# A change to a kernel

A Trainium2 kernel in raw Bass. Each change is traced through the code before it is run; then its result is given, and at the end why.

## The inputs

From the reference program:

~~~python
kernel_name = 'mk_metaformer_d1_conv_nchw256_r2_3c3033'
~~~

The reference program's inputs, by name, type and shape:

~~~text
x: float32 [1, 128, 40, 40]
L0_conv_w_qkv: float32 [384, 128]
L0_conv_b_qkv: float32 [384]
L0_conv_w_proj: float32 [128, 128]
L0_conv_b_proj: float32 [128]
L0_ffn_router_w: float32 [8, 128]
L0_ffn_w1: float32 [8, 128, 128]
L0_ffn_b1: float32 [8, 128]
L0_ffn_w2: float32 [8, 128, 128]
L0_ffn_b2: float32 [8, 128]
~~~

## The kernel

This version passes the check below. Parts that the changes do not touch are left out, as marked.

~~~python
from contextlib import ExitStack
import numpy as np
import concourse.bass as bass
from concourse import mybir
F32 = mybir.dt.float32
I32 = mybir.dt.int32
ALU = mybir.AluOpType
ACT = mybir.ActivationFunctionType
AX = mybir.AxisListType.X
C = 128
HEADS = 8
HC = C // HEADS
SZ = 40
L = SZ * SZ
K = 17
PAD = K // 2
K2 = K * K
PS = SZ + 2 * PAD
IMG = 3168
IMGP = PS + IMG
SLAB = (PS + 1) * K
NU = 9
FRONT, REAR = C - 1 - K, C - 1
GAP = REAR + FRONT
ZBUF = GAP + C * SLAB
NZK, NZV = 4, 4
SKEW = 1079
BIG = 1e30
Q = 400
NQ = L // Q
NB = 3
NC3 = 3 * C + K
KTW = NU * C + K
GW = 26
YP = SZ + 2 * 8 - 1
NCC = HC - 1
KH = SZ + 8
BOFF = 80
BW = 208
HB = C // 2
TKW = 216
NSPLIT = 4
KIMX = PS * (PS + 1)
NX = SZ + NCC - 1
GX = NX * (PS + 1)
GX0 = 21
XC = 4
NXC = SZ // XC
XE = XC * SZ
GROUPS = ((0, 4), (4, 8), (8, 12), (12, 15))
GIMG = (SZ - 1) * PS + SZ + NCC
TW = 32
NTW = C // TW
TS = TW // HC
NPS = TS + 1
PW, PL = 34, 8
PN = PL + PW * SZ + 4
NR = 23
E8 = 8
TT = 100
NT = L // TT
CT = Q // TT
PHASES = ((0,), (1,), (2, 3))
VGROUPS = 4
VD = (3, 3, 2, 2)
VQ = 8 * NCC
NATB = (7, 6, 7, 7)
PERMB = (0, 1, 2, 2)
CENB = (0, 1, 2, 7)
RNB = (4, 5, 4, 5)
SMALL = ((4, 0, 32), (1, 416, 424), (2, 400, 408))
COMBB = (4, 4, 2, 7)
YB = 3
BYPE = 3
NLINK = 17
def lanes():
    s = C - 1 - np.arange(C)
    co = 97 * s % C
    assert ((K2 * co) % C == s).all()
    return s, co, K2 * co // C
def consts():
# ... lines 82 to 109 left out
    t["edge_y"] = np.stack([yy & (p % 8 == a)[:, None] for a in range(8)], 1)
    j = np.arange(NPS)[None, None] + TS * (p[:, None, None] // TW)
    yy = y[None, :, None]
    t["slot_o"] = (p[:, None, None] >= HC * (j - 1) + yy % HC) & (p[:, None, None] < HC * j + yy % HC)
    t["row_of"] = np.arange(NR)[None] == (p // 8 + p % 8)[:, None]
    t["head_of"] = head[:, None] == p[None] % 8
    t["unperm"] = (HC * (p % 8) + p // 8)[:, None] == p[None]
    t["perm"] = t["unperm"].T
    t["slot_of"] = (np.arange(56)[None] - 24) == head[:, None]
    t["iota"] = np.broadcast_to(np.arange(8) - 8, (C, 8))
    off, at, parts = 0, {}, []
    for n, a in t.items():
        a = np.asarray(a, np.float32).reshape(C, -1)
        at[n] = (off, a.shape[1])
        off += a.shape[1]
        parts.append(a)
    return at, np.ascontiguousarray(np.concatenate(parts, 1))
CAT, CTAB = consts()
def touched_tile(u, i):
    top = 8 * u + TS * i + NPS - 2
    ys = [y for y in range(SZ) if 8 * u + TS * i - GW <= y + y // HC <= top]
    return (ys[0], ys[-1] + 1) if ys else None
EDGES = [x for x in range(SZ) if not PAD <= x < SZ - PAD]
def inner(x):
    return PAD <= x < SZ - PAD
def inner_until(x):
    return sum(inner(i) for i in range(x + 1))
# ... lines 137 to 148 left out
def turns(x):
    olds = [x - 2, x - 1] if x >= 2 else [x - 1]
    if len(olds) == 2 and olds[0] // K == olds[1] // K:
        return [("turn2", olds[0] % K, olds[0] // K)]
    return [("turn1", o % K, o // K) for o in olds]
def program(nc, x_in, wq_t, wqr_t, wk_t, wv_t, wp_t, bq_rot, bq_n, bkv, bproj, rw_t, w1, b1_t, w2, b2, ctab, out):
    with ExitStack() as ctx:
        def sb(name, cols, dt=F32):
            return ctx.enter_context(nc.sbuf_tensor(name, [C, cols], dt))
        def sem(name):
            return ctx.enter_context(nc.semaphore(name))
        def dram(name, n):
            return nc.dram_tensor(name, [n], F32, kind="Internal")
        def v(t, off, *dims, parts=C, p0=0):
            pitch = t[:].ap[0][0]
            return bass.AP(t[:].tensor, t[:].offset + p0 * pitch + off, [[pitch, parts]] + [list(d) for d in dims])
        def dv(t, off, *dims):
            return bass.AP(t[:].tensor, off, [list(d) for d in dims])
        con = sb("con", CTAB.shape[1])
        def cv(name, *dims, off=0, parts=C):
            o, n = CAT[name]
            return v(con, o + off, *(dims or [(1, n)]), parts=parts)
        kimg, vimg = sb("kimg", IMGP), sb("vimg", IMGP)
        xt, xln = sb("xt", 3 * NCC * SZ), sb("xln", NCC * XE)
        qrot, sbd = sb("qrot", SZ * YP), sb("sbd", SZ * YP)
        ebs = sb("ebs", L + 2 * NU * C)
        ebd, skb = ebs[:, 0:L], ebs[:, L:L + 2 * NU * C]
        wide = sb("wide", L + NX * SZ)
        frot = wide[:, 0:L]
        tok = frot
        att = [v(kimg, L + k * Q, (1, Q)) for k in range(NQ)]
        fin = [v(vimg, L + k * Q, (1, Q)) for k in range(NQ)]
        rn = [v(qrot, k * Q, (1, Q)) for k in range(NQ)]
        lg = wide[:, L:2 * L]
        dkx = wide[:, L:L + NX * SZ]
        qn = frot
        qb = [xln]
        qy = ebd
        den, rt = sb("den", SZ * NB), sb("rt", SZ * NB)
        uv = [sb(f"uv{i}", SLAB) for i in range(2)]
        sk = [skb[:, i * NU * C:(i + 1) * NU * C] for i in range(2)]
        zt = sb("zt", 3 * NU * C)
        slabs = sb("slabs", 2 * NU * C + 2 * KTW + 4 * 8 * KH + 2 * 8 * KH)
# ... lines 192 to 203 left out
        prb = sb("prb", 2 * L)
        pr = [prb[:, i * L:(i + 1) * L] for i in range(2)]
        kh = [prb[:, i * KTW:(i + 1) * KTW] for i in range(2)]
        kx = prb[:, 0:KIMX]
# ... lines 208 to 227 left out
        ps = ctx.enter_context(nc.psum_tensor("ps", [C, 8 * 512], F32))
        def bank(b, *dims, off=0, parts=C, p0=0):
            return v(ps, 512 * b + off, *dims, parts=parts, p0=p0)
        kimd, vimd = dram("kimd", (C + 2 * HC + 1) * KIMX), dram("vimd", (C + 2 * HC) * IMGP)
        qd = dram("qd", C * L)
        zsl = dram("zsl", (NZK + NZV) * ZBUF + GAP)
        frd = dram("frd", 2 * C * L)
        combd = dram("combd", E8 * L)
        names = """x_in w_q w_kv w_late consts const_set zero_img zero_buf gaps_in
            mean_ready centred sq_ready var_ready std_ready rstd_ready rstd_spread normed
            k_ready v_ready k_copied v_copied qn_ready qn_copied qn_out
            bq_scaled qy_ready qy_copied qr_ready qr_copied
            kx_zero kx_copied kx_out vim_out vim_in dk_ready gv_ready qb_zero kmul kadd
            zslab zt_ready zt_copied
            qhalf_in slab_copied w_ready inj_ready kt_half kt_turned scores_done shifted exps pt_done mask_ready masked inner_out
            kh_zero kh_copied eb_red av_done o_used fd_ready
            late_mats rot_first rot_out eb_perm eb_out vprod vprod_late vused vused_late rden rexp_ready r_nat rn_out att_nat
            xb_ready cen_ready cen_sq cen_out cen_var cen_std cen_rstd rstd_wide tokens logit_ready route second
            comb_t comb_copied h_ready comb_out c_ready gelu_done weighted y_done y_evac s_ready out_sent""".split()
        S = {n: sem(n) for n in names}
        zstored = [sem(f"zstored{i}") for i in range(2)]
        zskewed = [sem(f"zskewed{i}") for i in range(2)]
        stored = [sem(f"stored{i}") for i in range(2)]
        skewv = [sem(f"skewv{i}") for i in range(2)]
        gk_in = [sem(f"gk_in{i}") for i in range(2)]
        q_in = [sem(f"q_in{i}") for i in range(2)]
# ... lines 254 to 256 left out
        ZORDER = (0, 1, 2, 3)
        RROWS = ((0, 16, 0), (9, 32, 16), (25, 40, 39))
        TURNED = []
# ... lines 260 to 265 left out
        def zt_bank(n, g):
            return 4 + (3 * n + g) % 4
        def zrow(b):
            return b * ZBUF + GAP
        def store_slab(eng, b, src, done):
            eng.dma_start(dv(zsl, zrow(b), (SLAB, C), (1, SLAB)), src[:]).then_inc(done, 16)
        def load_skewed(eng, b, dst, off, done):
            eng.dma_start(v(dst, off, (1, SKEW)),
                          dv(zsl, zrow(b) - FRONT, (SLAB + 1, C), (1, SKEW))).then_inc(done, 16)
        def images_out(eng, img, d, done):
            eng.dma_start(dv(d, 0, (IMGP, C), (1, IMGP)), img[:]).then_inc(done, 16)
            eng.dma_start(dv(d, C * IMGP, (IMGP, 2 * HC), (1, IMGP)), v(img, 0, (1, IMGP), parts=2 * HC)).then_inc(done, 16)
        def images_in(eng, d, before, own, done):
            n = 8 * NCC
            eng.dma_start(v(before, 0, (1, GIMG), parts=n),
                          dv(d, (2 * HC + 1) * IMGP + 17 * PS + K + 1 - HC, (IMGP + 1, NCC), (HC * IMGP, 8), (1, GIMG))
                          ).then_inc(done, 16)
            eng.dma_start(v(own, 0, (1, GIMG), parts=n),
                          dv(d, K + 1 - HC, (IMGP + 1, NCC), (HC * IMGP, 8), (1, GIMG))).then_inc(done, 16)
        def edges_in(eng, part):
            a, n = ((0, GX0), (GX0, NX - GX0))[part]
            for dst, row in zip(gk[part], (2 * HC + 1, 0)):
                eng.dma_start(v(dst, 0, (1, n * (PS + 1)), parts=8 * NCC),
                              dv(kimd, row * KIMX + (K + 1 - HC + a) * (PS + 1), (KIMX + PS + 1, NCC), (HC * KIMX, 8),
                                 (1, n * (PS + 1)))).then_inc(gk_in[part], 16)
        def live(cc):
            return 8 * (NCC - cc)
        def vgroup(k, j):
            return sum(VD[:k]) + j
        def vlate(k, j):
            return sum(VGROUPS - n for n in VD[:k]) + j - VD[k]
        def members(j):
            return len(range(j, NCC, VGROUPS))
        def late_buf(n):
            return L * (n & 1)
        def weight_slab(k, e):
            return v(slabs, e * Q, (1, Q))
        def tiles_of(p):
            return CT * PHASES[p][0], CT * len(PHASES[p])
        def rt_(p, i, *dims):
            n = tiles_of(p)[1]
            return v(lg, (0, 300, 600)[p] + i * n * 8, *(dims or [(8, n), (1, 8)]), parts=TT)
        def comb_t(k):
            return v(pm[k // 2], k % 2 * Q, (1, Q), parts=E8)
        def comb_at(k):
            p = min(k, 2)
            return (0, 300, 600)[p] + 8 * (CT * k - tiles_of(p)[0])
        def rows_of(k):
            todo = []
            for g, (a, z, o) in enumerate(RROWS):
                lo, hi = max(a, 10 * k), min(z, 10 * k + 10)
                if lo < hi:
                    todo.append((g, lo, hi, SZ * (o + lo - a)))
            return todo
        def bands(x):
            full, split = halves_of(x)
            todo = []
            for dst, b, tiles in ((0, 0, [t for t in range(NB * NTW) if not full[t]]),
                                  (0, 1, [t for t in range(NB * NTW) if full[t]]), (1, 2, split)):
                for o in range(2):
                    own = tiles[o::2]
                    if own:
                        todo.append((dst, split[0] if dst else 0, own[0], len(own), b))
            return todo
        def bands_until(x):
            return sum(len(bands(i)) for i in range(x + 1))
        mm = nc.tensor.matmul
        def up_bank(k, e):
            return (1, 0, 5)[(E8 * (k - 1) + e) % 3] if k else (0, 5)[e & 1]
        @block.sync
        def _(sp):
# ... lines 337 to 350 left out
            def zk_store(n):
                sp.wait_ge(S["zslab"], n + 1)
                store_slab(sp, ZORDER[n], uv[n & 1], zstored[n & 1])
            def zk_load(n):
                sp.wait_ge(zstored[n & 1], 16 * (n // 2 + 1))
                if n >= 2:
                    sp.wait_ge(S["zt_ready"], 3 * (n - 1))
                load_skewed(sp, ZORDER[n], sk[n & 1], K * ZORDER[n], zskewed[n & 1])
            def q_load(c, g):
                if c < 2:
                    sp.wait_ge(S["qb_zero"], 2)
                    sp.wait_ge(S["qn_out"], 16)
                else:
                    sp.wait_ge(S["kmul"], XC * (c - 1))
                for cc in range(*GROUPS[g]):
                    n = NCC - cc
                    sp.dma_start(v(qb[c & 1], cc * XE, (1, XE), parts=8 * n),
                                 dv(qd, cc * L + c * XE, (0, n), (HC * L, 8), (1, XE))).then_inc(q_in[c & 1], 16)
# ... lines 369 to 394 left out
            def store(x):
                sp.wait_ge(S["slab_copied"], x + 1)
                if x >= NZV:
                    sp.wait_ge(skewv[x & 1], 16 * ((x - NZV) // 2 + 1))
                store_slab(sp, NZK + x % NZV, uv[x & 1], stored[x & 1])
            def load(x):
                sp.wait_ge(stored[x & 1], 16 * (x // 2 + 1))
                if x < 2:
                    sp.wait_ge(S["dk_ready"], 2)
                else:
                    sp.wait_ge(S["av_done"], x - 1)
                load_skewed(sp, NZK + x % NZV, sv[x & 1], 0, skewv[x & 1])
# ... lines 407 to 426 left out
                if i == SZ - 3:
                    sp.wait_ge(S["kt_turned"], 36)
                    sp.wait_ge(S["vim_out"], 32)
                    sp.wait_ge(S["kmul"], SZ)
                    images_in(sp, vimd, gv, gv_own, S["vim_in"])
            sp.wait_ge(S["gv_ready"], 1)
            sp.dma_start(v(w1s, 0, (C, E8), (1, C)), w1.rearrange("e d f -> d e f")).then_inc(S["w_late"], 16)
            sp.dma_start(v(w2s, 0, (C, E8), (1, C)), w2.rearrange("e d f -> d e f")).then_inc(S["w_late"], 16)
            def turn_out(a, z, done):
                for i in range(2):
                    sp.dma_start(dv(frd, i * C * L + a * Q, (L, C), (1, (z - a) * Q)), frot[:, a * Q:z * Q]).then_inc(done, 16)
            def turn_in(k):
                for y0, y1 in TURNED[k]:
                    r0 = K * y0 % C
                    sp.dma_start(v(sbd, y0 * SZ, (SZ, y1 - y0), (1, SZ)),
                                 dv(frd, r0 * L + y0 * SZ, (L, C), (K * L + SZ, y1 - y0), (1, SZ))).then_inc(nat_in[k], 16)
            sp.wait_ge(S["fd_ready"], SZ)
            turn_out(0, 1, S["rot_first"])
            turn_out(1, NQ, S["rot_out"])
            sp.wait_ge(S["inj_ready"], SZ)
            sp.wait_ge(S["rot_first"], 32)
            turn_in(0)
            sp.wait_ge(S["rot_out"], 32)
            for k in range(1, NQ):
                turn_in(k)
            def result(k):
                sp.wait_ge(S["y_evac"], k + 1)
                sp.dma_start(out[:, k * Q:(k + 1) * Q], fin[k]).then_inc(S["out_sent"], 16)
            result(0)
            sp.wait_ge(S["comb_copied"], NQ)
            sp.dma_start(dv(combd, 0, (Q, E8), (1, Q)), comb_t(NQ - 1)).then_inc(S["comb_out"], 16)
            sp.wait_ge(S["comb_out"], 16)
            sp.wait_ge(S["vused_late"], vlate(NQ - 1, VGROUPS - 1) + 1)
            sp.dma_start(v(slabs, 0, (1, E8 * Q)), dv(combd, 0, (0, C), (1, E8 * Q))).then_inc(weights_in, 16)
            for k in range(1, NQ):
                result(k)
            sp.wait_ge(S["out_sent"], 16 * NQ)
        @block.gpsimd
        def _(pool):
            gp = nc.gpsimd
            gp.memset(pm[0][:], 0.0).then_inc(S["zero_buf"], 1)
            gp.memset(kimg[:], 0.0).then_inc(S["zero_img"], 1)
            gp.memset(vimg[:], 0.0).then_inc(S["zero_img"], 1)
            pool.wait_ge(S["x_in"], 16 * NQ)
            pool.dma_start(con[:], ctab).then_inc(S["consts"], 16)
            gp.memset(pm[1][:], 0.0).then_inc(S["zero_buf"], 1)
            for i in range(2):
                gp.memset(sk[i][:], 0.0).then_inc(S["zero_buf"], 1)
            for i in range(2):
                gp.memset(v(sv[i], SKEW, (1, NU * C - SKEW)), 0.0).then_inc(S["zero_buf"], 1)
                gp.memset(v(kt[i], NU * C, (1, K)), 0.0).then_inc(S["zero_buf"], 1)
            gp.memset(qrot[:], 0.0).then_inc(S["zero_buf"], 1)
            gp.memset(sbd[:], 0.0).then_inc(S["zero_buf"], 1)
            pool.wait_ge(S["var_ready"], 1)
            gp.memset(kx, 0.0).then_inc(S["kx_zero"], 1)
            pool.wait_ge(S["qy_ready"], NQ)
            for i in range(2):
                gp.memset(qb[i][:], 0.0).then_inc(S["qb_zero"], 1)
            def spread(x):
                if x >= 2:
                    pool.wait_ge(S["scores_done"], NB * (x - 1))
                for dst, d0, a, n, b in bands(x):
                    gp.tensor_tensor(v((wb, wsplit)[dst][x & 1], TW * (a - d0), (2 * TW, n), (8, 4), (1, 8)),
                                     cv("band", (8, n), (K, 4), (1, 8), off=BOFF - 7 + x + 4 * a - HB * b),
                                     v((qrot, qhalf)[(a + b) & 1], x * YP + 4 * a, (8, n), (1, 4), (1, 8)), ALU.mult
                                     ).then_inc(S["w_ready"], 1)
            def boundary(x):
                pool.wait_ge(S["kadd"], x + 1)
                gp.tensor_tensor(v(inj[x & 1], 0, (8, KH), (1, 8)), cv("hot_of", (0, KH), (1, 8)),
                                 v(sbd, x * YP, (1, KH), (1, 8)), ALU.mult).then_inc(S["inj_ready"], 1)
            def mask(x):
                n = EDGES.index(x)
                if n >= 2:
                    pool.wait_ge(S["masked"], EDGES[n - 2] + 1)
                gp.tensor_tensor(v(mx[n & 1], 0, (SZ, 6), (1, SZ)), cv("rm", (SZ, 6), (1, SZ)),
                                 cv("cm", (SZ, 6), (0, SZ), off=x), ALU.mult).then_inc(S["mask_ready"], 1)
            def boundary_mul(x):
                c, xi = divmod(x, XC)
                pool.wait_ge(q_in[c & 1], 16 * NCC * (c // 2 + 1))
                if x >= 3:
                    pool.wait_ge(S["kadd"], x - 2)
                pool.wait_ge(S["kmul"], x)
                n = 8 * NCC
                gp.tensor_tensor(v(kprod[x % 3], 0, (1, NCC), (NCC, SZ), parts=n),
                                 v(qb[c & 1], xi * SZ, (XE, NCC), (1, SZ), parts=n),
                                 v(dkx, x * SZ, (SZ, NCC), (1, SZ), parts=n), ALU.mult).then_inc(S["kmul"], 1)
            pool.wait_ge(S["consts"], 16)
            pool.wait_ge(S["qr_copied"], NQ)
# ... lines 515 to 523 left out
            for i in range(SZ + 2):
                if i >= 1 and i + 1 < SZ:
                    pool.wait_ge(S["kt_turned"], i + 1)
                if 2 <= i + 1 < SZ:
                    spread(i + 1)
                if 2 <= i < SZ and not inner(i):
                    mask(i)
                if i + 3 < SZ:
                    boundary_mul(i + 3)
                if 2 <= i + 1 < SZ:
                    boundary(i + 1)
                if i == SZ - 1:
                    pool.wait_ge(S["vim_in"], 32)
                    gp.tensor_tensor(v(gv, 0, (1, GIMG), parts=8 * NCC), v(gv, 0, (1, GIMG), parts=8 * NCC),
                                     v(gv_own, 0, (1, GIMG), parts=8 * NCC), ALU.subtract).then_inc(S["gv_ready"], 1)
            def rexp_rows(k):
                if k == 0:
                    pool.wait_ge(S["rden"], 1)
                    pool.wait_ge(S["pt_done"], SZ)
                for g, lo, hi, at in rows_of(k):
                    last = gp.tensor_tensor(v(rexp, at, (SZ, hi - lo), (1, SZ)), v(rt, g, (0, hi - lo), (NB, SZ)),
                                            cv("row_of", (1, hi - lo), (0, SZ), off=lo - (HC * g - 7)), ALU.mult)
                last.then_inc(S["rexp_ready"], 1)
            def late_product(k, j):
                n, m = vlate(k, j), members(j)
                pool.wait_ge(S["eb_out"], k + 1)
                if n == 0:
                    pool.wait_ge(S["av_done"], SZ)
                    pool.wait_ge(S["gv_ready"], 1)
                if n >= 2:
                    pool.wait_ge(S["vused_late"], n - 1)
                src = v(scn, 2 * Q + k * Q, (0, m), (SZ, 10), (1, SZ), parts=VQ)
                gp.tensor_tensor(v(slabs, late_buf(n), (Q, m), (SZ, 10), (1, SZ), parts=VQ), src,
                                 v(gv, j + 10 * k * PS, (VGROUPS, m), (PS, 10), (1, SZ), parts=VQ), ALU.mult
                                 ).then_inc(S["vprod_late"], 1)
            def start_sum(k):
                pool.wait_ge(S["tokens"], k + 1)
                gp.tensor_tensor(fin[k], xt[:, k * Q:(k + 1) * Q], xln[:, k * Q:(k + 1) * Q], ALU.add
                                 ).then_inc(S["s_ready"], 1)
# ... lines 563 to 570 left out
            for k in range(NQ):
                start_sum(k)
        def norm_scalar(act, n0, src, dst, eps):
            for k in range(NQ):
                act.wait_ge(S["centred"], n0 + k + 1)
                nc.scalar.activation(dst[:, k * Q:(k + 1) * Q], src[:, k * Q:(k + 1) * Q], ACT.Square
                                     ).then_inc(S["sq_ready"], 1)
            act.wait_ge(S["var_ready"], n0 // NQ + 1)
            nc.scalar.activation(v(stat, 0, (1, NT), parts=TT), bank(0, (1, NT), parts=TT), ACT.Sqrt,
                                 bias=epst[0:TT, eps:eps + 1]).then_inc(S["std_ready"], 1)
# ... lines 581 to 591 left out
            def image(dst, b, ready, copied):
                act.wait_ge(S["zero_img"], b + 1)
                for k in range(NQ):
                    act.wait_ge(S[ready], k + 1)
                    nc.scalar.activation(v(dst, (PAD + 1 + 10 * k) * PS + PAD, (PS, 10), (1, SZ)),
                                         bank(k, (SZ, 10), (1, SZ)), ACT.Identity,
                                         bias=bk2[:, b:b + 1]).then_inc(S[copied], 1)
            def slab_of(img, x, dst):
                return nc.scalar.activation(v(dst, 0, (K, PS + 1), (1, K)), v(img, x, (PS, PS + 1), (1, K)), ACT.Copy)
            def zslab(n):
                act.wait_ge(S["k_copied"], NQ)
                if n >= 2:
                    act.wait_ge(zstored[n & 1], 16 * (n // 2))
                slab_of(kimg, K * ZORDER[n], uv[n & 1]).then_inc(S["zslab"], 1)
            def slab(x):
                if x < 2:
                    act.wait_ge(zstored[x & 1], 32)
                else:
                    act.wait_ge(stored[x & 1], 16 * (x // 2))
                slab_of(vimg, x, uv[x & 1]).then_inc(S["slab_copied"], 1)
# ... lines 612 to 618 left out
            def zt_copy(n):
                for g in range(3):
                    act.wait_ge(S["zt_ready"], 3 * n + g + 1)
                    w = (4, 4, 1)[g] * C
                    if ZORDER[n]:
                        dst = [v(zt, (ZORDER[n] - 1) * NU * C + 4 * g * C, (1, w))]
                    else:
                        dst = [v(kt[i], 4 * g * C, (1, w)) for i in range(2)]
                    for d in dst:
                        last = nc.scalar.activation(d, bank(zt_bank(n, g), (1, w)), ACT.Copy)
                    last.then_inc(S["zt_copied"], 1)
            zt_copy(0)
            zt_copy(1)
            def half_blocks(x):
                if x == 0:
                    act.wait_ge(S["zt_copied"], 3)
                    act.wait_ge(S["kx_out"], 32)
                else:
                    act.wait_ge(S["kt_turned"], x)
                a, b = kh[x & 1], kt[x & 1]
                nc.scalar.activation(v(a, 0, (1, KTW), parts=HB), v(b, 0, (1, KTW), parts=HB, p0=HB), ACT.Copy
                                     ).then_inc(S["kh_copied"], 1)
                nc.scalar.activation(v(a, 0, (1, KTW - C), parts=HB, p0=HB), v(b, C, (1, KTW - C), parts=HB), ACT.Copy
                                     ).then_inc(S["kh_copied"], 1)
            def exps(x):
                if x >= 2:
                    act.wait_ge(S["pt_done"], x - 1)
                for g in range(NB):
                    act.wait_ge(S["shifted"], NB * x + g + 1)
                    a = g * NC3
                    nc.scalar.activation(v(ex[x & 1], a, (1, NC3)), v(scn, (x & 1) * NB * NC3 + a, (1, NC3)), ACT.Exp,
                                         scale=-1.0, bias=lowest[:, NB * (x & 1) + g:NB * (x & 1) + g + 1],
                                         accum_out=den[:, NB * x + g:NB * x + g + 1]).then_inc(S["exps"], 1)
            def inner_rows(x):
                if inner(x):
                    act.wait_ge(S["pt_done"], x + 1)
                    act.wait_ge(S["av_done"], x - 1)
                    nc.scalar.activation(v(pm[x & 1], PL + HC * PW + 1, (PW, HC), (8, 3), (1, 8)),
                                         bank(3, (8, HC), (512, 3), (1, 8), off=56 + 8 * HC), ACT.Copy
                                         ).then_inc(S["inner_out"], 1)
# ... lines 659 to 672 left out
            def copy_eb(k):
                act.wait_ge(S["eb_perm"], k + 1)
                nc.scalar.activation(v(scn, 2 * Q + k * Q, (1, Q)), bank(PERMB[k], (1, Q)), ACT.Copy
                                     ).then_inc(S["eb_out"], 1)
            def copy_rn(k):
                act.wait_ge(S["r_nat"], k + 1)
                nc.scalar.activation(rn[k], bank(RNB[k], (1, Q)), ACT.Copy).then_inc(S["rn_out"], 1)
            def centred(k):
                act.wait_ge(S["cen_ready"], k + 1)
                if k == 1:
                    act.wait_ge(S["cen_var"], 1)
                nc.scalar.activation(sq[k], bank(CENB[k], (1, Q)), ACT.Square).then_inc(S["cen_sq"], 1)
                nc.scalar.activation(cen[k], bank(CENB[k], (1, Q)), ACT.Copy).then_inc(S["cen_out"], 1)
            def deviation(p):
                t0, n = tiles_of(p)
                act.wait_ge(S["cen_var"], PHASES[p][-1] + 1)
                nc.scalar.activation(v(stat, t0, (1, n), parts=TT), bank(SMALL[p][0], (1, n), off=SMALL[p][1], parts=TT),
                                     ACT.Sqrt, bias=epst[0:TT, 1:2]).then_inc(S["cen_std"], 1)
            def second(p):
                act.wait_ge(S["route"], NLINK * p + 8)
                n = tiles_of(p)[1]
                nc.scalar.activation(rt_(p, 8, (1, n)), rt_(p, 7, (1, n)), ACT.Tanh, scale=-0.5).then_inc(S["second"], 1)
            def gelu(k, e):
                t = E8 * k + e
                act.wait_ge(S["h_ready"], t + 1)
                if k:
                    act.wait_ge(S["weighted"], t - (E8 - 1))
                nc.scalar.activation(hb[e], bank(up_bank(k, e), (1, Q)), ACT.Gelu, bias=b1s[:, e:e + 1]
                                     ).then_inc(S["gelu_done"], 1)
            def copy_comb(k):
                act.wait_ge(S["comb_t"], k + 1)
                nc.scalar.activation(comb_t(k), bank(COMBB[k], (1, Q), parts=E8), ACT.Copy
                                     ).then_inc(S["comb_copied"], 1)
# ... lines 706 to 747 left out
        def norm_tensor(pe, n0, src, waits, between=lambda: None):
# ... lines 749 to 769 left out
        def _(pe):
# ... lines 771 to 796 left out
            def zturn(n):
                pe.wait_ge(zskewed[n & 1], 16 * (n // 2 + 1))
                for g in range(3):
                    if 3 * n + g >= 4:
                        pe.wait_ge(S["zt_copied"], 3 * n + g - 3)
                    for i in range((4, 4, 1)[g]):
                        last = nc.tensor.transpose(bank(zt_bank(n, g), (1, C), off=i * C),
                                                   v(sk[n & 1], (4 * g + i) * C, (1, C)), cv("ident", (1, C)))
                    last.then_inc(S["zt_ready"], 1)
# ... lines 806 to 823 left out
                    def score(i, n, w, first):
                        b = NTW * g + i + n
                        mm(bank(g, (1, NC3), parts=TW, p0=TW * i), w, v((kt, kh)[b & 1][x & 1], b // 2 * C, (1, NC3)),
                           start=first, stop=False, skip_group_check=True)
                    def join(i):
                        t = NTW * g + i
                        return mm(bank(g, (1, C), parts=TW, p0=TW * i), v(inj[x & 1], t * TW, (1, TW)),
                                  cv("unperm", (1, C)), start=False, stop=True, skip_group_check=True)
# ... lines 832 to 857 left out
            def products(x):
                pe.wait_ge(S["masked"], x + 1)
                pe.wait_ge(skewv[x & 1], 16 * (x // 2 + 1))
                if x >= 1:
                    pe.wait_ge(S["o_used"], x)
                parts = [(u, i, *touched_tile(u, i)) for u in range(NU) for i in range(NTW) if touched_tile(u, i)]
                for u, i, a, z in parts:
# ... lines 865 to 871 left out
            def eb_rows(k):
                pe.wait_ge(S["eb_red"], SZ)
                pe.wait_ge(S["shifted"], NB * SZ)
                if k == 3:
                    pe.wait_ge(S["vprod"], vgroup(3, 0))
                for p in range(2):
                    last = mm(bank(PERMB[k], (1, Q)), cv("perm"), v(ebs, p * L + k * Q, (1, Q)), start=(p == 0), stop=(p == 1))
                last.then_inc(S["eb_perm"], 1)
            def rn_rows(k):
                pe.wait_ge(S["masked"], SZ)
                pe.wait_ge(S["rexp_ready"], k + 1)
                if k >= 2:
                    pe.wait_ge(S["rn_out"], k - 1)
                todo = rows_of(k)
                for n, (g, lo, hi, at) in enumerate(todo):
                    last = mm(bank(RNB[k], (1, SZ * (hi - lo)), off=SZ * (lo - 10 * k)), cv("head_of"),
                              v(rexp, at, (1, SZ * (hi - lo))), start=(n == 0), stop=(n == len(todo) - 1),
                              skip_group_check=True)
                last.then_inc(S["r_nat"], 1)
            def turned_back(k):
                if k < 2:
                    pe.wait_ge(S["masked"], SZ)
                    pe.wait_ge(S["o_used"], SZ)
                else:
                    pe.wait_ge(S["att_nat"], (1, 3)[k - 2])
                pe.wait_ge(nat_in[k], 16 * len(TURNED[k]))
                mm(bank(NATB[k], (1, Q)), cv("perm"), v(sbd, k * Q, (1, Q)), start=True, stop=False, skip_group_check=True)
            def vsum(k, j):
                late = j >= VD[k]
                if late:
                    n = vlate(k, j)
                    pe.wait_ge(S["vprod_late"], n + 1)
                else:
                    n = vgroup(k, j)
                    pe.wait_ge(S["vprod"], n + 1)
                for m in range(members(j)):
                    n8 = live(j + VGROUPS * m)
                    src = v(slabs, late_buf(n) + m * Q, (1, Q), parts=n8) if late else v(pr[n & 1], m * Q, (1, Q), parts=n8)
                    last = mm(bank(NATB[k], (1, Q), parts=TW, p0=TW * m), cv("slot_of", (1, TW), off=24 - 8 * j, parts=n8), src,
                              start=False, stop=(j + VGROUPS * (m + 1) >= HC - 1 and j >= 2), skip_group_check=True)
                last.then_inc(S["vused_late" if late else "vused"], 1)
            def x_part(k):
                pe.wait_ge(S["xb_ready"], 1)
                pe.wait_ge(S["late_mats"], 4)
                if k < 3:
                    pe.wait_ge(S["vprod"], (VD[0], VD[0] + VD[1], sum(VD))[k])
                else:
                    pe.wait_ge(S["att_nat"], NQ)
                mm(bank(CENB[k], (1, Q)), mmat[:], xt[:, k * Q:(k + 1) * Q], start=True, stop=False, skip_group_check=True)
            def att_part(k):
                pe.wait_ge(S["att_nat"], k + 1)
                mm(bank(CENB[k], (1, Q)), wpm[:], att[k], start=False, stop=True, skip_group_check=True
                   ).then_inc(S["cen_ready"], 1)
            def variance(k):
                p = min(k, 2)
                pe.wait_ge(S["cen_sq"], k + 1)
                if k:
                    pe.wait_ge(S["cen_out"], k + 1)
                else:
                    pe.wait_ge(S["rn_out"], 3)
                for i in range(CT):
                    last = mm(bank(SMALL[p][0], (1, 1), off=SMALL[p][1] + CT * k + i - tiles_of(p)[0], parts=TT),
                              sq[k][:, i * TT:(i + 1) * TT], mean_w[:, 0:1], start=True, stop=True, skip_group_check=True)
                last.then_inc(S["cen_var"], 1)
            def rstd_rows(k):
                pe.wait_ge(S["cen_rstd"], min(k, 2) + 1)
                pe.wait_ge(S["cen_out"], k + 1)
                for i in range(CT):
                    last = nc.tensor.transpose(bank(CENB[k], (1, TT), off=i * TT), v(stat, NT + CT * k + i, (0, C), parts=TT),
                                               cv("ident", (1, TT), parts=TT))
                last.then_inc(S["rstd_wide"], 1)
            def logits(k):
                p = min(k, 2)
                pe.wait_ge(S["cen_std"], p + 1)
                pe.wait_ge(S["cen_out"], k + 1)
                for i in range(CT):
                    last = mm(bank(SMALL[p][0], (1, 8), off=SMALL[p][2] + 8 * (CT * k + i - tiles_of(p)[0]), parts=TT),
                              cen[k][:, i * TT:(i + 1) * TT], rw[:], start=True, stop=True, skip_group_check=True)
                last.then_inc(S["logit_ready"], 1)
            def up(k, e):
                t = E8 * k + e
                pe.wait_ge(S["tokens"], k + 1)
                if k == 0 and e == 1:
                    pe.wait_ge(S["rn_out"], NQ)
                if k == 0 and e >= 2:
                    pe.wait_ge(S["gelu_done"], e - 1)
                if k == 1 and e == 0:
                    pe.wait_ge(S["weighted"], E8)
                if t > E8:
                    pe.wait_ge(S["gelu_done"], t - 2)
                mm(bank(up_bank(k, e), (1, Q)), v(w1s, e * C, (1, C)), v(xln, k * Q, (1, Q)),
                   start=True, stop=True).then_inc(S["h_ready"], 1)
# ... lines 964 to 978 left out
            def comb_rows(k):
                pe.wait_ge(S["route"], NLINK * (min(k, 2) + 1))
                if k == 1:
                    pe.wait_ge(S["weighted"], E8)
                if k >= 2:
                    pe.wait_ge(S["tokens"], k + 1)
                for i in range(CT):
                    last = nc.tensor.transpose(bank(COMBB[k], (1, TT), off=TT * i, parts=E8),
                                               v(lg, comb_at(k) + E8 * i, (1, E8), parts=TT),
                                               cv("ident", (1, TT), parts=TT))
                last.then_inc(S["comb_t"], 1)
            def y_start(k):
                if k:
                    pe.wait_ge(S["y_evac"], k)
                pe.wait_ge(S["att_nat"], k + 1)
                mm(bank(YB, (1, Q)), wp[:], att[k], start=True, stop=False, skip_group_check=True)
            def y_bias(k):
                pe.wait_ge(S["comb_copied"], k + 1)
                mm(bank(YB, (1, Q)), v(b2s, 0, (1, C), parts=E8), comb_t(k),
                   start=False, stop=False, skip_group_check=True)
            def down(k, e):
                t = E8 * k + e
                pe.wait_ge(S["weighted"], t + 1)
                mm(bank(YB, (1, Q)), v(w2s, e * C, (1, C)), hw[e & 1], start=False, stop=(e == E8 - 1),
                   skip_group_check=True).then_inc(S["y_done"], 1)
            for i in range(SZ + 2):
                if i < SZ:
# ... lines 1006 to 1011 left out
                    turn_probs(i - 1)
                if i == SZ + 1:
                    eb_rows(0)
                if 0 <= i - 2 < SZ:
                    products(i - 2)
            eb_rows(1)
            eb_rows(2)
            rn_rows(0)
            rn_rows(1)
            turned_back(0)
            vsum(0, 0)
            vsum(0, 1)
            turned_back(1)
            vsum(0, 2)
            vsum(0, 3)
            x_part(0)
            rn_rows(2)
            vsum(1, 0)
            att_part(0)
            vsum(1, 1)
            rn_rows(3)
            variance(0)
            vsum(1, 2)
            rstd_rows(0)
            logits(0)
            vsum(1, 3)
            pe.wait_ge(S["w_late"], 16 * 7)
            up(0, 0)
            up(0, 1)
            turned_back(2)
            vsum(2, 0)
            x_part(1)
            y_start(0)
            spread(0, 0)
            comb_rows(0)
            y_bias(0)
            spread(0, 1)
            def step(k, e):
                t = E8 * k + e + (3 if k else 2)
                if t < E8 * NQ and (k or t < E8):
                    up(t // E8, t % E8)
                down(k, e)
                if k < BYPE and e + 2 < E8:
                    spread(k, e + 2)
            step(0, 0)
            att_part(1)
            vsum(2, 1)
            step(0, 1)
            variance(1)
            vsum(2, 2)
            step(0, 2)
            logits(1)
            rstd_rows(1)
            vsum(2, 3)
            step(0, 3)
            eb_rows(3)
            turned_back(3)
            step(0, 4)
            vsum(3, 0)
            vsum(3, 1)
            step(0, 5)
            vsum(3, 2)
            vsum(3, 3)
            step(0, 6)
            x_part(2)
            att_part(2)
            step(0, 7)
            x_part(3)
            att_part(3)
            for e in range(3):
                up(1, e)
            comb_rows(1)
            spread(1, 0)
# ... lines 1085 to 1108 left out
        def normalise(dve, n0, k, cen, dst):
            c = slice(k * Q, (k + 1) * Q)
            dve.wait_ge(S["rstd_spread"], n0 + k + 1)
            nc.vector.tensor_tensor(dst[:, c], cen[:, c], bank(4 + k, (1, Q)), ALU.mult).then_inc(S["normed"], 1)
        def norm_vector(dve, n0, src, cen, dst, chunks):
            for k in range(NQ):
                c = slice(k * Q, (k + 1) * Q)
                dve.wait_ge(S["mean_ready"], n0 + k + 1)
                nc.vector.tensor_tensor(cen[:, c], src[:, c], bank(k, (1, Q)), ALU.subtract).then_inc(S["centred"], 1)
            dve.wait_ge(S["std_ready"], n0 // NQ + 1)
            nc.vector.reciprocal(v(stat, NT, (1, NT), parts=TT), v(stat, 0, (1, NT), parts=TT)).then_inc(S["rstd_ready"], 1)
            for k in range(chunks):
                normalise(dve, n0, k, cen, dst)
        @block.vector
        def _(dve):
# ... lines 1124 to 1152 left out
            def edge_difference(part):
                a, z = ((0, GX0), (GX0, NX))[part]
                n = 8 * NCC
                dve.wait_ge(gk_in[part], 32)
                tt(v(dkx, a * SZ, (SZ, z - a), (1, SZ), parts=n),
                   v(gk[part][0], K, (PS + 1, z - a), (1, SZ), parts=n),
                   v(gk[part][1], 0, (PS + 1, z - a), (1, SZ), parts=n), ALU.subtract).then_inc(S["dk_ready"], 1)
            def boundary_add(x):
                dve.wait_ge(S["kmul"], x + 1)
                n = 8 * NCC
                nc.vector.tensor_reduce(v(sbd, x * YP + 7, (1, SZ), parts=n), v(kprod[x % 3], 0, (NCC, SZ), (1, NCC), parts=n),
                                        AX, ALU.add).then_inc(S["kadd"], 1)
# ... lines 1165 to 1179 left out
            def shift(x, g):
                dve.wait_ge(S["scores_done"], NB * x + g + 1)
                if x >= 2:
                    dve.wait_ge(S["exps"], NB * (x - 2) + g + 1)
                i = NB * (x & 1) + g
                nc.vector.tensor_tensor_reduce(v(scn, i * NC3, (1, NC3)), bank(g, (1, NC3)), cv("pos"), 1.0, 3e38,
                                               ALU.add, ALU.min, lowest[:, i:i + 1]).then_inc(S["shifted"], 1)
# ... lines 1187 to 1212 left out
            def pick_out(x):
                dve.wait_ge(S["av_done"], x + 1)
                if x >= 1:
                    dve.wait_ge(S["fd_ready"], x)
                tt(osel[:], bank(6, (1, NPS * SZ)), cv("slot_o"), ALU.mult).then_inc(S["o_used"], 1)
            def pick_sum(x):
                dve.wait_ge(S["o_used"], x + 1)
                nc.vector.tensor_reduce(v(frot, x, (SZ, SZ)), v(osel, 0, (NPS, SZ), (1, NPS)), AX, ALU.add
                                        ).then_inc(S["fd_ready"], 1)
# ... lines 1222 to 1233 left out
            for i in range(2):
                nc.vector.memset(v(kh[i], KTW - C, (1, C), parts=HB, p0=HB), 0.0).then_inc(S["kh_zero"], 1)
            dve.wait_ge(S["kh_zero"], 2)
            turn(1)
            dve.wait_ge(S["k_ready"], NQ)
            dve.wait_ge(S["v_ready"], NQ)
            dve.wait_ge(S["w_late"], 80)
            tt(mmat[:], cv("ident", (1, C)), mean_w[:], ALU.subtract).then_inc(S["late_mats"], 1)
            nc.vector.tensor_reduce(epst[:, 2:3], wp[:], AX, ALU.add).then_inc(S["late_mats"], 1)
            dve.wait_ge(S["late_mats"], 2)
            nc.vector.tensor_scalar(epst[:, 3:4], epst[:, 2:3], -1.0 / C, None, ALU.mult).then_inc(S["late_mats"], 1)
            dve.wait_ge(S["late_mats"], 3)
            nc.vector.tensor_scalar(wpm[:], wp[:], epst[:, 3:4], None, ALU.add).then_inc(S["late_mats"], 1)
            def product(k, j):
                n = vgroup(k, j)
                dve.wait_ge(S["eb_out"], k + 1)
                if n == 0:
                    dve.wait_ge(S["gv_ready"], 1)
                if n >= 2:
                    dve.wait_ge(S["vused"], n - 1)
                tt(v(pr[n & 1], 0, (Q, VGROUPS), (SZ, 10), (1, SZ), parts=VQ),
                   bank(PERMB[k], (0, VGROUPS), (SZ, 10), (1, SZ), parts=VQ),
                   v(gv, j + 10 * k * PS, (VGROUPS, VGROUPS), (PS, 10), (1, SZ), parts=VQ), ALU.mult).then_inc(S["vprod"], 1)
            for i in range(SZ + 3):
                if i == SZ + 2:
# ... lines 1259 to 1266 left out
                    turn(i + 2)
                if 0 <= i - 1 < SZ:
                    weigh(i - 1)
                if i == SZ:
                    dve.wait_ge(S["exps"], NB * SZ)
                    nc.vector.reciprocal(rt[:], den[:]).then_inc(S["rden"], 1)
                if i + 2 < SZ:
                    boundary_add(i + 2)
            def attend(k):
                dve.wait_ge(S["vused_late"], vlate(k, VGROUPS - 1) + 1)
                dve.wait_ge(S["rn_out"], k + 1)
                tt(att[k], bank(NATB[k], (1, Q)), rn[k], ALU.mult).then_inc(S["att_nat"], 1)
            def rstd(p):
                t0, n = tiles_of(p)
                dve.wait_ge(S["cen_std"], p + 1)
                nc.vector.reciprocal(v(stat, NT + t0, (1, n), parts=TT), v(stat, t0, (1, n), parts=TT)
                                     ).then_inc(S["cen_rstd"], 1)
            def norm(k):
                dve.wait_ge(S["rstd_wide"], k + 1)
                tt(xln[:, k * Q:(k + 1) * Q], cen[k], bank(CENB[k], (1, Q)), ALU.mult).then_inc(S["tokens"], 1)
            count = [0]
            def link(ins, last=False):
                count[0] += 1
                ins.then_inc(S["route"], 1)
                if not last:
                    dve.wait_ge(S["route"], count[0])
            red = lambda o, i, op: nc.vector.tensor_reduce(o, i, AX, op)
            def rcol(p, i, wide=False):
                n = tiles_of(p)[1]
                return v(lg, 1400 + 60 * p + i * n, (1, n), *([(0, 8)] if wide else []), parts=TT)
# ... lines 1297 to 1323 left out
            def weighted(k, e):
                t = E8 * k + e
                dve.wait_ge(S["gelu_done"], t + 1)
                if k < BYPE:
                    dve.wait_ge(S["c_ready"], t + 1)
                elif e == 0:
                    dve.wait_ge(weights_in, 16)
                if t >= 2:
                    dve.wait_ge(S["y_done"], t - 1)
                tt(hw[e & 1], hb[e], bank((6, 4)[e & 1], (1, Q)) if k < BYPE else weight_slab(k, e), ALU.mult
                   ).then_inc(S["weighted"], 1)
            def finish(k):
                dve.wait_ge(S["y_done"], E8 * (k + 1))
                dve.wait_ge(S["s_ready"], k + 1)
                tt(fin[k], fin[k], bank(YB, (1, Q)), ALU.add).then_inc(S["y_evac"], 1)
# ... lines 1339 to 1344 left out
            product(1, 2)
            norm(0)
            route_first(0)
            attend(1)
            route_rest(0)
            product(2, 0)
            weighted(0, 0)
            product(2, 1)
            weighted(0, 1)
            rstd(1)
            weighted(0, 2)
            norm(1)
            weighted(0, 3)
            attend(2)
            route_first(1)
            weighted(0, 4)
            product(3, 0)
            route_rest(1)
            weighted(0, 5)
            product(3, 1)
            weighted(0, 6)
            attend(3)
            weighted(0, 7)
            finish(0)
            rstd(2)
            weighted(1, 0)
            norm(2)
            weighted(1, 1)
            norm(3)
            weighted(1, 2)
            route_first(2)
# ... lines 1376 to 1384 left out
def kernel(x, L0_conv_w_qkv, L0_conv_b_qkv, L0_conv_w_proj, L0_conv_b_proj,
# ... lines 1386 to 1408 left out
    args = [nc.dram_tensor(n, list(a.shape), F32, kind="ExternalInput").ap() for n, a in arrays.items()]
    out = nc.dram_tensor("out", [C, L], F32, kind="ExternalOutput").ap()
# ... lines 1411 to 1414 left out
~~~

## The check

Each version is built for the chip and then run in the instruction-level simulator with its race detector on. The run must end, and the outputs must be finite and agree with the reference within bounds. A version can fail by a data race, a semaphore race, a deadlock, NaN or inf, wrong values, a read of memory that it has not written, or a refusal by the build. The simulator fills memory that was never written with NaN and refuses most reads of bytes that still belong to an earlier tile.

## Change 1, to the kernel above

~~~diff
--- before.py
+++ after.py
@@ -62,7 +62,7 @@
 CT = Q // TT
 PHASES = ((0,), (1,), (2, 3))
 VGROUPS = 4
-VD = (3, 3, 2, 2)
+VD = (3, 3, 3, 3)
 VQ = 8 * NCC
 NATB = (7, 6, 7, 7)
 PERMB = (0, 1, 2, 2)
@@ -116,6 +116,7 @@
     t["unperm"] = (HC * (p % 8) + p // 8)[:, None] == p[None]
     t["perm"] = t["unperm"].T
     t["slot_of"] = (np.arange(56)[None] - 24) == head[:, None]
+    t["alive"] = p[:, None] // 8 < NCC - np.arange(HC)[None]
     t["iota"] = np.broadcast_to(np.arange(8) - 8, (C, 8))
     off, at, parts = 0, {}, []
     for n, a in t.items():
@@ -179,6 +180,7 @@
         att = [v(kimg, L + k * Q, (1, Q)) for k in range(NQ)]
         fin = [v(vimg, L + k * Q, (1, Q)) for k in range(NQ)]
         rn = [v(qrot, k * Q, (1, Q)) for k in range(NQ)]
+        slots = [v(qrot, L + j * C, (1, C)) for j in range(VGROUPS)]
         lg = wide[:, L:2 * L]
         dkx = wide[:, L:L + NX * SZ]
         qn = frot
@@ -241,7 +243,7 @@
             zslab zt_ready zt_copied
             qhalf_in slab_copied w_ready inj_ready kt_half kt_turned scores_done shifted exps pt_done mask_ready masked inner_out
             kh_zero kh_copied eb_red av_done o_used fd_ready
-            late_mats rot_first rot_out eb_perm eb_out vprod vprod_late vused vused_late rden rexp_ready r_nat rn_out att_nat
+            late_mats slots_ready rot_first rot_out nat_done eb_perm eb_out vprod vprod_late vused vused_late rden rexp_ready r_nat rn_out att_nat
             xb_ready cen_ready cen_sq cen_out cen_var cen_std cen_rstd rstd_wide tokens logit_ready route second
             comb_t comb_copied h_ready comb_out c_ready gelu_done weighted y_done y_evac s_ready out_sent""".split()
         S = {n: sem(n) for n in names}
@@ -433,8 +435,8 @@
             sp.dma_start(v(w1s, 0, (C, E8), (1, C)), w1.rearrange("e d f -> d e f")).then_inc(S["w_late"], 16)
             sp.dma_start(v(w2s, 0, (C, E8), (1, C)), w2.rearrange("e d f -> d e f")).then_inc(S["w_late"], 16)
             def turn_out(a, z, done):
-                for i in range(2):
-                    sp.dma_start(dv(frd, i * C * L + a * Q, (L, C), (1, (z - a) * Q)), frot[:, a * Q:z * Q]).then_inc(done, 16)
+                sp.dma_start(dv(frd, a * Q, (L, C), (C * L, 2), (1, (z - a) * Q)),
+                             v(wide, a * Q, (0, 2), (1, (z - a) * Q))).then_inc(done, 16)
             def turn_in(k):
                 for y0, y1 in TURNED[k]:
                     r0 = K * y0 % C
@@ -444,9 +446,9 @@
             turn_out(0, 1, S["rot_first"])
             turn_out(1, NQ, S["rot_out"])
             sp.wait_ge(S["inj_ready"], SZ)
-            sp.wait_ge(S["rot_first"], 32)
+            sp.wait_ge(S["rot_first"], 16)
             turn_in(0)
-            sp.wait_ge(S["rot_out"], 32)
+            sp.wait_ge(S["rot_out"], 16)
             for k in range(1, NQ):
                 turn_in(k)
             def result(k):
@@ -478,7 +480,7 @@
             gp.memset(qrot[:], 0.0).then_inc(S["zero_buf"], 1)
             gp.memset(sbd[:], 0.0).then_inc(S["zero_buf"], 1)
             pool.wait_ge(S["var_ready"], 1)
-            gp.memset(kx, 0.0).then_inc(S["kx_zero"], 1)
+            gp.memset(prb[:], 0.0).then_inc(S["kx_zero"], 1)
             pool.wait_ge(S["qy_ready"], NQ)
             for i in range(2):
                 gp.memset(qb[i][:], 0.0).then_inc(S["qb_zero"], 1)
@@ -533,6 +535,11 @@
                 if 2 <= i + 1 < SZ:
                     boundary(i + 1)
                 if i == SZ - 1:
+                    for j in range(VGROUPS):
+                        gp.tensor_tensor(v(qrot, L + j * C, (TW, VGROUPS), (1, TW)),
+                                         cv("slot_of", (0, VGROUPS), (1, TW), off=24 - 8 * j),
+                                         cv("alive", (VGROUPS, VGROUPS), (0, TW), off=j), ALU.mult
+                                         ).then_inc(S["slots_ready"], 1)
                     pool.wait_ge(S["vim_in"], 32)
                     gp.tensor_tensor(v(gv, 0, (1, GIMG), parts=8 * NCC), v(gv, 0, (1, GIMG), parts=8 * NCC),
                                      v(gv_own, 0, (1, GIMG), parts=8 * NCC), ALU.subtract).then_inc(S["gv_ready"], 1)
@@ -889,13 +896,9 @@
                               skip_group_check=True)
                 last.then_inc(S["r_nat"], 1)
             def turned_back(k):
-                if k < 2:
-                    pe.wait_ge(S["masked"], SZ)
-                    pe.wait_ge(S["o_used"], SZ)
-                else:
-                    pe.wait_ge(S["att_nat"], (1, 3)[k - 2])
                 pe.wait_ge(nat_in[k], 16 * len(TURNED[k]))
-                mm(bank(NATB[k], (1, Q)), cv("perm"), v(sbd, k * Q, (1, Q)), start=True, stop=False, skip_group_check=True)
+                mm(bank(NATB[k], (1, Q)), cv("perm"), v(sbd, k * Q, (1, Q)), start=False, stop=True, skip_group_check=True
+                   ).then_inc(S["nat_done"], 1)
             def vsum(k, j):
                 late = j >= VD[k]
                 if late:
@@ -904,11 +907,16 @@
                 else:
                     n = vgroup(k, j)
                     pe.wait_ge(S["vprod"], n + 1)
+                pe.wait_ge(S["slots_ready"], VGROUPS)
+                if j == 0 and k < 2:
+                    pe.wait_ge(S["masked"], SZ)
+                    pe.wait_ge(S["o_used"], SZ)
+                elif j == 0:
+                    pe.wait_ge(S["att_nat"], (1, 3)[k - 2])
                 for m in range(members(j)):
-                    n8 = live(j + VGROUPS * m)
-                    src = v(slabs, late_buf(n) + m * Q, (1, Q), parts=n8) if late else v(pr[n & 1], m * Q, (1, Q), parts=n8)
-                    last = mm(bank(NATB[k], (1, Q), parts=TW, p0=TW * m), cv("slot_of", (1, TW), off=24 - 8 * j, parts=n8), src,
-                              start=False, stop=(j + VGROUPS * (m + 1) >= HC - 1 and j >= 2), skip_group_check=True)
+                    src = v(slabs, late_buf(n) + m * Q, (1, Q)) if late else v(pr[n & 1], m * Q, (1, Q))
+                    last = mm(bank(NATB[k], (1, Q), parts=TW, p0=TW * m), slots[j][:, TW * m:TW * (m + 1)], src,
+                              start=(j == 0), stop=False, skip_group_check=True)
                 last.then_inc(S["vused_late" if late else "vused"], 1)
             def x_part(k):
                 pe.wait_ge(S["xb_ready"], 1)
@@ -1018,12 +1026,11 @@
             eb_rows(2)
             rn_rows(0)
             rn_rows(1)
-            turned_back(0)
             vsum(0, 0)
             vsum(0, 1)
-            turned_back(1)
             vsum(0, 2)
             vsum(0, 3)
+            turned_back(0)
             x_part(0)
             rn_rows(2)
             vsum(1, 0)
@@ -1035,10 +1042,10 @@
             rstd_rows(0)
             logits(0)
             vsum(1, 3)
+            turned_back(1)
             pe.wait_ge(S["w_late"], 16 * 7)
             up(0, 0)
             up(0, 1)
-            turned_back(2)
             vsum(2, 0)
             x_part(1)
             y_start(0)
@@ -1063,15 +1070,16 @@
             logits(1)
             rstd_rows(1)
             vsum(2, 3)
+            turned_back(2)
             step(0, 3)
             eb_rows(3)
-            turned_back(3)
             step(0, 4)
             vsum(3, 0)
             vsum(3, 1)
             step(0, 5)
             vsum(3, 2)
             vsum(3, 3)
+            turned_back(3)
             step(0, 6)
             x_part(2)
             att_part(2)
@@ -1273,7 +1281,7 @@
                 if i + 2 < SZ:
                     boundary_add(i + 2)
             def attend(k):
-                dve.wait_ge(S["vused_late"], vlate(k, VGROUPS - 1) + 1)
+                dve.wait_ge(S["nat_done"], k + 1)
                 dve.wait_ge(S["rn_out"], k + 1)
                 tt(att[k], bank(NATB[k], (1, Q)), rn[k], ALU.mult).then_inc(S["att_nat"], 1)
             def rstd(p):
@@ -1351,6 +1359,7 @@
             weighted(0, 0)
             product(2, 1)
             weighted(0, 1)
+            product(2, 2)
             rstd(1)
             weighted(0, 2)
             norm(1)
@@ -1363,6 +1372,7 @@
             weighted(0, 5)
             product(3, 1)
             weighted(0, 6)
+            product(3, 2)
             attend(3)
             weighted(0, 7)
             finish(0)
~~~

### Trace

1. Hunks in order.
- `VD` becomes (3,3,3,3): `vgroup`, `vlate`, and the thresholds built on them.
- `consts` gains "alive", 16 columns of `con`.
- `slots`: four views of `qrot`, columns 1600..2111.
- Semaphores `slots_ready` and `nat_done`.
- `turn_out`: one DMA with a repeated source instead of two; waits 32 become 16.
- The Pool memset covers all of `prb` instead of `kx`.
- Pool builds `slots` at i = 39.
- `turned_back` closes the group instead of opening it; banks 7, 6, 7, 7.
- `vsum`: new waits, 128-row operands, start at j == 0.
- PE call order changes. `attend` waits on `nat_done`. DVE gains `product(2, 2)` and `product(3, 2)`.

2. Counts. `vgroup(k,j)` is now 3k+j, so n runs 0..11. `vlate(k,3)` is k, so late n runs 0..3. PE calls the early sums in the order (0,0),(0,1),(0,2),(1,0)…(3,2), matching n. The Pool loop calling `late_product` is in lines left out. The weights DMA waits `vlate(NQ - 1, VGROUPS - 1) + 1` = 4, which equals the number of late sums.

3. Legality of `slots`. `qrot` has 40·55 = 2200 columns; 1600+512 = 2112 fits. `slot_of` has 56 columns, and offset 24-8j spans at most 24..55. "alive" reads j+4m, at most 15, of 16. GpSimd touches SBUF only. Constant growth is 64 bytes per partition; the full sum cannot be formed from what is printed.

4. Does the write into `qrot` hit live data? `spread(39)` reads up to the end of `qrot`, but Pool issues it at i = 38, before the build at i = 39. Both run on Pool, at the same partitions; what orders the `spread` reads up to `spread(38)` is the wait in `mask(39)`, `masked` ≥ 38, ahead of the build, and `spread(39)` reads only columns 2145..2199, past `slots`. `rn[k]` occupies columns 0..1599. The left-out part of the kernel hides the `qhalf` load; `spread` consumes `qhalf`, so that load precedes. PE waits `slots_ready` ≥ 4 before any read.

5. Mask values. The old matmul used rows below `live(cc)` = 8(15-cc). The new mask is p//8 < 15-cc, the same set. For m=3, j=2, cc=14: rows 0..7 survive. For j=3 `members` is 3, so m stays 0..2. The weights are the same with zeros elsewhere.

6. Zeros multiply rows formerly not read; could those hold NaN? Rows up to 119 of `pr` are written by each product over `parts=VQ`. Rows 120..127 are never written by a product. `kx` is 56·57 = 3192 columns, `prb` 3200; the eight missing columns at the end of `pr[1]` are exactly what `gp.memset(prb[:], 0.0)` now covers. Afterwards `kh` writes finite values over 2338 columns on both 64-row halves. Finite times zero is zero.

7. The same question for `slabs`. Late sums read columns 0..1199 and 1600..2799. The first 2338 columns are the two `kt`, then come the two `sv`. `sv` gets `SKEW` columns on all partitions by DMA and its tail by Pool memset; `kt` gets nine blocks from `zt_copy` and its tail by memset. The exact view lines are left out, but the size expression counts both pairs. PE already waited `skewv` and turned keys for those writers.

8. Ordering of the extra rows in `prb`: PE waits `slots_ready`, a later Pool completion than the memset; the `kh` writers were awaited for the scores. DVE's `product` follows `gv_ready`, also later on Pool. No unordered pair appears.

9. PSUM bits. `vsum(k, 0)` has four members, at partitions 0, 32, 64, 96, each with `start=True`. By the Trainium skill's PSUM page, the clear covers the bank times the quadrants written, so each clears only its own quadrant and sets 400 columns. j=1, 2 add in all four, j=3 in three. `turned_back` with `start=False` then adds over 128 partitions where every bit is set. No stale accumulation results.

10. Bank reuse. Bank 7 for k=2: `vsum(2, 0)` waits `att_nat` ≥ 1; for k=3 it waits ≥ 3. For k<2 it waits `masked` and `o_used` ≥ 40, the guards removed from `turned_back`. Bank 6 is later taken by PE `spread`, whose body is left out; `turned_back(1)` is issued before it. `attend(k)` waits `nat_done` ≥ k+1, attached to the closing matmul, and the closings run in k order.

11. Bank 2 carries permuted rows for k=2 and 3. `eb_rows(3)` waits `vprod` ≥ `vgroup(3, 0)` = 9, that is `product(2, 2)`. `x_part(2)` waits `sum(VD)` = 12. Both scaled with `VD`.

12. Is there a cycle around `product(2, 2)`? It is n=8 and waits `vused` ≥ 7, given by `vsum(2, 0)`, before `step(0, 0)`. PE wants it at `vsum(2, 2)`, after `step(0, 1)` and `variance(1)`; DVE has it directly after `weighted(0, 1)`. No cycle.

13. Around `product(3, 2)`: n=11 waits `vused` ≥ 10, from `vsum(3, 0)` after `step(0, 4)`. It follows `weighted(0, 6)`, which needs `y_done` ≥ 5 (`down(0, 4)`), `gelu_done` 7 (`up(0, 6)` in step 4) and `c_ready` 7 (`spread(0, 6)` in step 4). PE wants it at `vsum(3, 2)` after step 5, whose `down` needs only `weighted(0, 5)`. No cycle.

14. Around the attends. `attend(1)` needs `turned_back(1)`, placed before `up(0, 0)`; the last thing PE needs from DVE by then is `product(1, 2)`, which precedes. `attend(2)` follows `weighted(0, 3)`; `turned_back(2)` stands after `vsum(2, 3)`, before `step(0, 3)`. `attend(3)` needs `turned_back(3)`, before `step(0, 6)`, and `step(0, 7)` needs `weighted(0, 7)` behind it. `late_product(3, 3)` needs `vused_late` ≥ 2 and `eb_out` 4. All proceed.

15. `turn_out`: source `(0, 2)` then (1, n), destination (L,128),(C·L,2),(1,n); shapes match at 128×2×n, and the two copies are disjoint in `frd`. The DMA page permits a repeated source. Each raises its semaphore by 16, and both printed waits are 16. Any other wait on these names would be in lines left out; none is printed.

16. Weighing: every new count, bank and wait closes. The forecast is a pass, with residual doubt in the hidden views and hidden waits.

Verdict before the run: it passes the check (chance of passing: 86 in 100).

### Result

The version passed the check. It also gave the right result on a Trainium2 chip.

## Why change 1 passed

A near version read memory that it had not written, or went out of bounds:

~~~text
RuntimeError: Attempt to read data for sbuf tensor prb (id: 29) accessed memory that's partially uninitialized
~~~

From that version to this one:

~~~diff
--- before.py
+++ after.py
@@ -481,5 +481,5 @@
             gp.memset(sbd[:], 0.0).then_inc(S["zero_buf"], 1)
             pool.wait_ge(S["var_ready"], 1)
-            gp.memset(kx, 0.0).then_inc(S["kx_zero"], 1)
+            gp.memset(prb[:], 0.0).then_inc(S["kx_zero"], 1)
             pool.wait_ge(S["qy_ready"], NQ)
             for i in range(2):
~~~

The riskiest point is the widened read in `vsum`. `v(pr[n & 1], m * Q, (1, Q))` now takes all 128 rows and relies on zeros in `slots` to cancel the dead ones, while `product` still writes only `parts=VQ`, which is 120 rows. Rows 120 to 127 therefore need another writer.

`gp.memset(prb[:], 0.0)` fills all 3200 columns. The near version cleared `kx`, which is `prb[:, 0:KIMX]`, 56·57 = 3192 columns. Columns 3192 to 3199 on those eight rows then had no printed writer: the `kh` views stop at column 2338. They are columns 1592 to 1599 of `pr[1]`, inside the m = 3 slice, so `vsum(0, 1)` is likely the first read to meet them. The message names `prb` as "partially uninitialized" but not the instruction; the memset is the only line that differs.

The deciding rule comes from the check and the message: a matmul's read of unwritten bytes is refused, whatever weight multiplies them. The sums stay right because the "alive" mask equals the old `live(cc)` cut and `start=(j == 0)` opens each 32-row quadrant. The near version on a chip: not run.

The trace in hindsight. Step 6 decided it: it asked who writes rows 120 to 127 and found the eight columns that only the widened memset covers, which the near version bears out: its memset leaves out just those columns, though the message names only `prb`. The recounted values agree: `vgroup(3, 0)` = 9, `sum(VD)` = 12, 4 late sums, `slots` ending at column 2112 of 2200. Step 4 rested on the left-out `qhalf` load, step 7 on the inferred order of `sv` and `kt` inside `slabs`, steps 2 and 10 on hidden calls and the PE `spread` body, and step 15 on possible hidden waits. The pass settles for the simulator that the 128-row `slabs` reads meet written bytes and that no cycle forms; the right result on the chip agrees.

To carry over. When a matmul's operand is widened to more partitions under zero weights, count rows and columns of every earlier write against the new read; a memset through a narrower view of the same buffer can miss a few columns.
